# A change to a kernel

A Trainium2 kernel in raw Bass. Each change is traced through the code before it is run; then its result is given, and at the end why.

## The inputs

From the reference program:

~~~python
kernel_name = 'mk_sandwich_d1_jaxref_r8_9dc564'
~~~

The reference program's inputs, by name, type and shape:

~~~text
L0_attn_x: float32 [8, 256, 128]
L0_attn_W_qkv: float32 [128, 384]
L0_attn_b_qkv: float32 [384]
L0_attn_W_out: float32 [128, 128]
L0_attn_b_out: float32 [128]
L0_attn_rel_bias: float32 [257, 16]
L0_ffn_w1_w: float32 [512, 128]
L0_ffn_w1_s: float32 [512]
L0_ffn_w2_w: float32 [512, 128]
L0_ffn_w2_s: float32 [512]
L0_ffn_h1_w: float32 [512, 512]
L0_ffn_h1_s: float32 [512]
L0_ffn_h2_w: float32 [512, 512]
L0_ffn_h2_s: float32 [512]
L0_ffn_w3_w: float32 [128, 512]
L0_ffn_w3_s: float32 [128]
~~~

## The kernel

This version passes the check below. Parts that the changes do not touch are left out, as marked.

~~~python
import concourse.bass as bass
from concourse import mybir
from contextlib import ExitStack
F32 = mybir.dt.float32
F32R = mybir.dt.float32r
I32 = mybir.dt.int32
AX = mybir.AxisListType
ALU = mybir.AluOpType
ACT = mybir.ActivationFunctionType
B, S, D = 8, 256, 128
H, DK = 16, 8
HID = 512
P = 128
EPS = 1e-5
TOK = B * S
NT = TOK // P
TPB = S // P
MAX_REL = 128
REL = 2 * MAX_REL + 1
WIN = P + S
EXT = WIN + P - 1
CH = 512
NCH = TOK // CH
TPC = CH // P
NK = HID // P
PAIRS = H // 2
GROUPS = H // 4
HALF = H // 2
PARTS = 4
KROWS = PARTS * DK
VC = DK + 1
PADS = 128
PRING = 4
W1, W2, W_H1, W_H2, W3 = 0, HID, 2 * HID, 2 * HID + NK * HID, 2 * HID + 2 * NK * HID
WCOLS = W3 + NK * D
WPIECE = 512
def windows(ap, start, step, count, width):
    return bass.AP(tensor=ap.tensor, offset=ap.offset + start, ap=[list(ap.ap[0]), [step, count], [1, width]])
def reverse(ap):
    n = ap.shape[-1]
    return bass.AP(tensor=ap.tensor, offset=ap.offset + n - 1, ap=[list(ap.ap[0]), [-1, n]])
def reverse_rows(ap):
    (row, m), (_, n) = ap.ap[1], ap.ap[2]
    return bass.AP(tensor=ap.tensor, offset=ap.offset + n - 1, ap=[list(ap.ap[0]), [row, m], [-1, n]])
def twice(ap):
    return bass.AP(tensor=ap.tensor, offset=ap.offset, ap=[list(ap.ap[0]), [0, 2], list(ap.ap[1])])
def build(nc, x, wq, wk, wv, bq, bk, bv, wo, bo, ext, ext_max, w1, s1, w2, s2, h1, h1s, h2, h2s, w3, w3s,
          ident_in, out):
    ctx = ExitStack()
    with ctx:
        def sb(name, shape, dt=F32):
            return ctx.enter_context(nc.sbuf_tensor(name, shape, dt))
        def sem(name):
            return ctx.enter_context(nc.semaphore(name))
# ... lines 55 to 70 left out
        z_parts = sb("z_parts", [P, 2, TOK], F32R)
        w_hi = sb("w_hi", [P, WCOLS], F32R)
# ... lines 73 to 83 left out
        g_parts = room[:, 0:2 * NK * TOK].rearrange("p (a k n) -> p a k n", a=2, k=NK)
# ... lines 85 to 105 left out
        w_lo = big[:, 0:WCOLS]
# ... lines 107 to 109 left out
        hs = sb("hs", [P, 4, NK])
        w3s_sb = sb("w3s_sb", [P, 1])
        act_f = ring[:, 0:2 * NK * CH].rearrange("p (a k n) -> p a k n", a=2, k=NK)
        gate = sb("gate", [P, 2, CH])
        y3T = y_and_z[:, 0:CH]
        x_norm = (xn, y_and_z[:, :].rearrange("p (t d) -> p t d", t=TPC))
        st = [ctx.enter_context(nc.psum_tensor(f"st{i}", [P, 2, 2 * S], F32)) for i in range(2)]
        ms = [ctx.enter_context(nc.psum_tensor(f"ms{i}", [P, 2, S], F32)) for i in range(2)]
        pv = ctx.enter_context(nc.psum_tensor("pv", [P, 512], F32))
        misc = ctx.enter_context(nc.psum_tensor("misc", [P, 512], F32))
        bank = [st[0][:, 0, :], st[0][:, 1, :], st[1][:, 0, :], st[1][:, 1, :],
                ms[0][:, :, :].rearrange("p a n -> p (a n)"), ms[1][:, :, :].rearrange("p a n -> p (a n)"),
                pv[:, :], misc[:, :]]
        TBANK, QBANK, KBANK = (0, 4), (1, 5), (2, 7)
        HBANK = ((0, 1, 2, 3), (4, 5, 6, 3))
        q_dram = nc.dram_tensor("q_parts", (2, P, TOK), F32, kind="Internal").ap()
        k_dram = nc.dram_tensor("k_parts", (3, P, TOK), F32, kind="Internal").ap()
# ... lines 127 to 132 left out
        ffn_w_in = [sem(f"ffn_w_in{i}") for i in range(5)]
# ... lines 134 to 157 left out
        ms_read = sem("ms_read")
# ... lines 159 to 163 left out
        oT_set = sem("oT_set")
# ... lines 165 to 169 left out
        y_read = sem("y_read")
# ... lines 171 to 175 left out
        z_hi_set = sem("z_hi_set")
        z_lo_set = sem("z_lo_set")
        w_hi_set = sem("w_hi_set")
        w_lo_set = sem("w_lo_set")
# ... lines 180 to 183 left out
        up_ready = sem("up_ready")
        silu_done = sem("silu_done")
        gate_set = sem("gate_set")
        g_hi_set = sem("g_hi_set")
        g_lo_pool = sem("g_lo_pool")
        g_lo_dve = sem("g_lo_dve")
# ... lines 190 to 205 left out
        def layer_parts(c, i, k):
            if i == 0:
                return a1_parts[:, 0, k, :], a1_parts[:, 1, k, :]
            tok = bass.ds(c * CH, CH)
            return g_parts[:, 0, k, tok], g_parts[:, 1, k, tok]
        ROW_DMAS = PARTS
        PARTS_OUT = 5 * 16
        def load_table(eng, g):
            eng.dma_start(bias_raw[g][:, :, :],
                          bass.AP(tensor=ext.tensor, offset=4 * g * EXT,
                                  ap=[[1, P], [EXT, 4], [1, WIN]])).then_inc(raw_in[g % 2], 16)
        scale = float(1.0 / DK ** 0.5)
        def matrix_of(piece):
            return sum(piece * WPIECE >= at for at in (W2, W_H1, W_H2, W3))
        WPIECES = WCOLS // WPIECE
        PIECES_AT = ((), (0, 1), (), (2,), (3, 4), (5,), (6, 7), (8, 9, 10))
        @block.sync
        def _(sp):
            xv = x.rearrange("(t p) d -> p t d", p=P)
            for c, (dst, src) in enumerate(((ident, ident_in), (wq_sb, wq), (wk_sb, wk), (wv_sb, wv))):
                sp.dma_start(xs[:, c * TPC:(c + 1) * TPC, :], xv[:, c * TPC:(c + 1) * TPC, :]).then_inc(x_in[c], 16)
                sp.dma_start(dst[:, :], src).then_inc(qkv_w_in, 16)
            def load_bias_max(half):
                sp.dma_start(bias_max[:, HALF * half:HALF * (half + 1), :],
                             bass.AP(tensor=ext_max.tensor, offset=HALF * half * EXT,
                                     ap=[[1, P], [EXT, HALF], [1, WIN]])).then_inc(max_bias_in[half], 16)
            load_bias_max(0)
            def store_parts(c):
                tok = slice(c * CH, (c + 1) * CH)
                sp.wait_ge(qk_hi_set, c * 2 + 2)
                sp.dma_start(q_dram[0, :, tok], qk_hi[c][:, 0, :].bitcast(F32)).then_inc(parts_out[c > 0], 16)
                for plane in (0, 2):
                    sp.dma_start(k_dram[plane, :, tok], qk_hi[c][:, 1, :].bitcast(F32)).then_inc(parts_out[c > 0], 16)
                sp.wait_ge(qk_lo_set, c * 2 + 2)
                sp.dma_start(q_dram[1, :, tok], qk_lo[c][:, 0, :].bitcast(F32)).then_inc(parts_out[c > 0], 16)
                sp.dma_start(k_dram[1, :, tok], qk_lo[c][:, 1, :].bitcast(F32)).then_inc(parts_out[c > 0], 16)
            def load_rows(b, par, half):
                for c in range(0, PARTS, 2):
                    r = 2 * 32 * half + DK * c
                    for rows, dram, part in ((q_rows, q_dram, 0), (k_rows, k_dram, c // 2)):
                        src = bass.AP(tensor=dram.tensor, offset=(part * P + half * HALF) * TOK + b * S,
                                      ap=[[H * TOK, 2 * DK], [TOK, HALF], [1, S]])
                        sp.dma_start(rows[r:r + 2 * DK, par, :, :].bitcast(F32), src).then_inc(rows_in[half][par], 16)
            def load_mrow(b, par, half):
                sp.wait_ge(mrow_set, b * 2 + 1 + half)
                r = 64 * half + KROWS
                sp.dma_start(q_rows[r:r + 1, par, :, :].bitcast(F32), mrow[:, half, :].bitcast(F32)).then_inc(mrow_in[half], 16)
            store_parts(0)
            sp.wait_ge(parts_out[0], PARTS_OUT)
            for half in range(2):
                load_rows(0, 0, half)
            load_bias_max(1)
            sp.wait_ge(table_lo_set, 1)
            load_table(sp, 2)
            for half in range(2):
                load_rows(1, 1, half)
            sp.wait_ge(qk_hi_set, NCH * 2)
            sp.wait_ge(qk_lo_set, NCH * 2)
            load_table(sp, 3)
            load_mrow(0, 0, 0)
            for c in range(1, NCH):
                store_parts(c)
            sp.wait_ge(parts_out[1], (NCH - 1) * PARTS_OUT)
            def batch(b, par, more=True, ahead=True):
                load_mrow(b, par, 1)
                if ahead:
                    sp.wait_ge(st_ready, b * PAIRS + PAIRS // 2)
                    load_rows(b + 2, par, 0)
                if more:
                    load_mrow(b + 1, 1 - par, 0)
                if ahead:
                    sp.wait_ge(st_ready, b * PAIRS + PAIRS)
                    load_rows(b + 2, par, 1)
            with sp.Fori(0, (B - 2) // 2) as i:
                batch(i * 2, 0)
                batch(i * 2 + 1, 1)
            batch(B - 2, 0, ahead=False)
            batch(B - 1, 1, more=False, ahead=False)
            ov = out.rearrange("(t p) d -> p t d", p=P)
            for i, (dst, src) in enumerate(((hs[:, 0, :], s1), (hs[:, 1, :], s2), (hs[:, 2, :], h1s), (hs[:, 3, :], h2s),
                                              (w3s_sb[:, :], w3s))):
                sp.dma_start(dst, src).then_inc(scales_in, 16)
            sp.wait_ge(ms_read, B * 2 * PAIRS)
            for i, (at, src) in enumerate(((W1, w1), (W2, w2), (W_H1, h1), (W_H2, h2), (W3, w3))):
                sp.dma_start(w_lo[:, at:at + src.shape[-1]], src).then_inc(ffn_w_in[i], 16)
            with sp.Fori(0, NCH) as c:
                sp.wait_ge(out_set, c + 1)
                sp.dma_start(ov[:, bass.ds(c * TPC, TPC), :], xs[:, bass.ds(c * TPC, TPC), :]).then_inc(out_done, 16)
            sp.wait_ge(out_done, NCH * 16)
        @block.gpsimd
        def _(pool):
            nc.gpsimd.memset(mhalf[:, :], -0.5).then_inc(const_set, 1)
            pool.wait_ge(const_set, 1)
            def inv_std(n, width, at=0):
                pool.wait_ge(var_set, n)
                nc.gpsimd.tensor_tensor(rstd[:, at:at + width], mv[:, at:at + width, 1], mhalf[:, 0:width],
                                        ALU.pow).then_inc(rstd_set, 1)
            for c in range(NCH):
                inv_std(c + 1, TPC, c * TPC)
                if c == 0:
                    nc.gpsimd.memset(vx[:, :, :, DK:VC], 1.0).then_inc(const_set, 1)
            pool.wait_ge(rstd_set, NCH)
            nc.gpsimd.memset(k_rows[KROWS:KROWS + 1, :, :, :].bitcast(F32), 1.0).then_inc(ones_set, 1)
            pool.wait_ge(ones_set, 1)
            r = 64 + KROWS
            nc.gpsimd.memset(k_rows[r:r + 1, :, :, :].bitcast(F32), 1.0).then_inc(ones_set, 1)
            pool.wait_ge(ones_set, 2)
            for g in range(GROUPS):
                pool.wait_ge(table_hi_set, g + 1)
                nc.gpsimd.tensor_tensor(table[:, 1, 4 * g:4 * g + 4, :], reverse_rows(bias_raw[g][:, :, :]),
                                        table[:, 0, 4 * g:4 * g + 4, :].bitcast(F32),
                                        ALU.subtract).then_inc(table_lo_set, 1)
            pool.wait_ge(v_set, NCH)
            def keep_near(b, par):
                nc.gpsimd.tensor_copy(v_near[:, par, :, :, :],
                                      vx[:, bass.ds(b * TPB, TPB), :, :]).then_inc(v_near_set, 1)
            keep_near(0, 0)
            keep_near(1, 1)
            def batch(b, par):
                pool.wait_ge(pv_ready, b * GROUPS + GROUPS)
                keep_near(b + 2, par)
                inv_std(b * 2 + NCH + 1, TPB)
                inv_std(b * 2 + NCH + 2, TPB)
            with pool.Fori(0, (B - 2) // 2) as i:
                batch(i * 2, 0)
                batch(i * 2 + 1, 1)
            for b in (B - 2, B - 1):
                inv_std(b * 2 + NCH + 1, TPB)
                inv_std(b * 2 + NCH + 2, TPB)
            with pool.Fori(0, NCH) as c:
                for k in range(0, NK, 2):
                    pool.wait_ge(g_hi_set, c * NK + (k + 1))
                    tok = bass.ds(c * CH, CH)
                    nc.gpsimd.tensor_tensor(g_parts[:, 1, k, tok], act_f[:, 0, k, :],
                                            g_parts[:, 0, k, tok].bitcast(F32), ALU.subtract).then_inc(g_lo_pool, 1)
            with pool.Fori(0, NCH) as c:
                inv_std(c + NCH + 2 * B + 1, TPC)
        @block.vector
        def _(dve):
            nc.vector.memset(pv[:, :], 0.0).then_inc(psum_zeroed, 1)
            held = [0]
            def hold(semaphore, value):
                dve.wait_ge(semaphore, value)
                if not isinstance(value, int):
                    held[0] += 1
                    nc.vector.memset(pad[0:1, held[0] % PADS:held[0] % PADS + 1], 0.0)
            def moments(src, tiles, base, at=0):
                for t in range(tiles):
                    last = nc.vector.bn_stats(stats[:, t, :], src(t))
                last.then_inc(dve_order, 1)
                hold(dve_order, base + 1)
                for t in range(tiles):
                    last = nc.vector.bn_aggr(mv[:, at + t, :], stats[:, t, :])
                last.then_inc(dve_order, 1)
                dve.wait_ge(dve_order, base + 2)
                var = mv[:, at:at + tiles, 1]
                nc.vector.tensor_scalar(var, var, EPS, None, ALU.add).then_inc(var_set, 1)
            def normalize(dst, src, t, at=0):
                return nc.vector.tensor_scalar(dst, src, mv[:, at + t, 0:1], rstd[:, at + t:at + t + 1],
                                               ALU.subtract, ALU.mult)
            def x_moments(c):
                dve.wait_ge(x_in[c], 16)
                moments(lambda t: xs[:, c * TPC + t, :], TPC, c * 2, c * TPC)
            def x_normalize(c):
                dve.wait_ge(rstd_set, c + 1)
                if c >= 2:
                    dve.wait_ge(xnT_ready, c - 1)
                for t in range(TPC):
                    last = normalize(x_norm[c % 2][:, t, :], xs[:, c * TPC + t, :], t, c * TPC)
                last.then_inc(xn_set, 1)
# ... lines 376 to 380 left out
            dve.wait_ge(qkv_w_in, 112)
            nc.vector.tensor_scalar(bq_sb[:, 0:1], bq_sb[:, 0:1], scale, None, ALU.mult).then_inc(bq_scaled, 1)
            x_moments(3)
            nc.vector.tensor_copy(identr[:, :], ident[:, :]).then_inc(identr_set, 1)
            for c in range(NCH):
                if c + 2 < NCH:
# ... lines 387 to 398 left out
            def maxima(b, s):
                for it in range(TPB):
                    hold(ms_ready, b * (2 * PAIRS) + (2 * s + it + 1))
                    for k in range(2):
                        h = 2 * s + k
                        col = P - it * P
                        last = nc.vector.tensor_tensor_reduce(
                            out=ms[it][:, k, :], in0=ms[it][:, k, :], in1=reverse(bias_max[:, h, WIN - S - col:WIN - col]), scale=1.0,
                            scalar=-3.4e38, op0=ALU.add, op1=ALU.max, accum_out=mx[:, it, h:h + 1])
                    last.then_inc(ms_read, 1)
            base = 2 * NCH
            def weigh(b, it):
                dve.wait_ge(o_ready, b * TPB + it + 1)
                heads = misc[:, :].rearrange("p (h c) -> p h c", h=H)
                n = b * 6 + base + 1 + it
                nc.vector.reciprocal(rsum[:, :], heads[:, :, DK]).then_inc(dve_order, 1)
                dve.wait_ge(dve_order, n)
                nc.vector.tensor_tensor(
                    on[:, it, :].rearrange("p (h d) -> p h d", h=H), heads[:, :, 0:DK],
                    rsum[:, :].rearrange("p (h o) -> p h o", o=1).broadcast_to((P, H, DK)),
                    ALU.mult).then_inc(on_set, 1)
            dve.wait_ge(out_w_in, 32)
            def attn_moments(b):
                dve.wait_ge(y_ready, b + 1)
                nc.vector.tensor_tensor(y[:, :, :], misc[:, 0:TPB * D].rearrange("p (t d) -> p t d", t=TPB),
                                        bo_bc[:, :].rearrange("p (o d) -> p o d", o=1).broadcast_to((P, TPB, D)),
                                        ALU.add).then_inc(y_read, 1)
                hold(y_read, b + 1)
                moments(lambda t: y[:, t, :], TPB, b * 6 + base + 2)
            def residual(b, tile):
                dve.wait_ge(rstd_set, b * 2 + NCH + 1)
                for t in range(TPB):
                    last = normalize(y[:, t, :], y[:, t, :], t)
                last.then_inc(y_norm, 1)
                dve.wait_ge(y_norm, b + 1)
                xb = xs[:, bass.ds(b * TPB, TPB), :] if not isinstance(b, int) else xs[:, TPB * b:TPB * b + TPB, :]
                nc.vector.tensor_tensor(xb, xb, y[:, :, :], ALU.add).then_inc(x1_set, 1)
                hold(x1_set, b + 1)
                moments(lambda t: xs[:, bass.ds(b * TPB + t, 1), :].rearrange("p o d -> p (o d)"), TPB,
                        b * 6 + base + 4)
            def second_norm(b):
                dve.wait_ge(rstd_set, b * 2 + NCH + 2)
                if not (isinstance(b, int) and b == 0):
                    dve.wait_ge(zT_ready, b)
                for t in range(TPB):
                    last = normalize(z[:, t, :], xs[:, bass.ds(b * TPB + t, 1), :].rearrange("p o d -> p (o d)"), t)
                last.then_inc(z_set, 1)
            def z_low(b):
                dve.wait_ge(z_hi_set, b + 1)
                tok = bass.ds(b * S, S)
                nc.vector.tensor_tensor(z_parts[:, 1, tok], misc[:, 0:S], z_parts[:, 0, tok].bitcast(F32),
                                        ALU.subtract).then_inc(z_lo_set, 1)
            def weights_low(piece):
                cols = slice(piece * WPIECE, (piece + 1) * WPIECE)
                dve.wait_ge(w_hi_set, piece + 1)
                nc.vector.tensor_tensor(w_lo[:, cols], w_lo[:, cols], w_hi[:, cols].bitcast(F32),
                                        ALU.subtract).then_inc(w_lo_set, 1)
                dve.wait_ge(w_lo_set, piece + 1)
                nc.vector.tensor_reduce(w_low_max[:, piece:piece + 1], w_lo[:, cols], AX.X, ALU.max,
                                        apply_absolute_value=True).then_inc(w_low_max_set, 1)
            for s in range(PAIRS):
                dve.wait_ge(max_bias_in[s // (PAIRS // 2)], 16)
                maxima(0, s)
            def batch(b, par, post=True, more=True):
                for s in range(PAIRS):
                    if not more:
                        for piece in PIECES_AT[s]:
                            weights_low(piece)
                    if post:
                        if s in (2, 3):
                            weigh(b - 1, s - 2)
                        if s == 5:
                            attn_moments(b - 1)
                        if s == 6:
                            residual(b - 1, None)
                    if more:
                        maxima(b + 1, s)
                    if post and s == 6:
                        second_norm(b - 1)
                    if post and s == 7:
                        z_low(b - 1)
            batch(0, 0, post=False)
            with dve.Fori(0, (B - 2) // 2) as i:
                batch(i * 2 + 1, 1)
                batch(i * 2 + 2, 0)
            batch(B - 1, 1, more=False)
            dve.wait_ge(w_low_max_set, WPIECES)
            nc.vector.tensor_reduce(w_low_top[:, :], w_low_max[:, :], AX.X, ALU.max).then_inc(w_low_top_set, 1)
            weigh(B - 1, 0)
            weigh(B - 1, 1)
            attn_moments(B - 1)
            residual(B - 1, None)
            second_norm(B - 1)
            z_low(B - 1)
            dve.wait_ge(w_low_row, 1)
            nc.vector.tensor_reduce(w_low_any[:, :], bank[0][0:1, 0:P], AX.X, ALU.max).then_inc(w_low_any_set, 1)
            dve.wait_ge(scales_in, 80)
            def gates(c, first=False):
                def low(k):
                    dve.wait_ge(g_hi_set, c * NK + (k + 1))
                    tok = bass.ds(c * CH, CH)
                    nc.vector.tensor_tensor(g_parts[:, 1, k, tok], act_f[:, 0, k, :],
                                            g_parts[:, 0, k, tok].bitcast(F32), ALU.subtract).then_inc(g_lo_dve, 1)
                for k in range(NK):
                    dve.wait_ge(silu_done, c * NK + (k + 1))
                    if not first:
                        if k % 2 == 0:
                            dve.wait_ge(g_lo_pool, c * (NK // 2) + (k // 2 - NK // 2 + 1))
                        else:
                            hold(g_lo_dve, c * (NK // 2) + (k // 2 - NK // 2 + 1))
                    nc.vector.scalar_tensor_tensor(
                        out=act_f[:, 0, k, :], in0=bank[2 * k + 1], scalar=hs[:, 1, k:k + 1],
                        in1=gate[:, k % 2, :], op0=ALU.mult, op1=ALU.mult).then_inc(gate_set, 1)
                    if k == 2:
                        low(1)
                low(3)
            gates(0, first=True)
            with dve.Fori(1, NCH) as c:
                gates(c)
            base3 = base + 6 * B
            def layer_low(c, i):
                for k in range(NK):
                    dve.wait_ge((a1_hi_set, a2_hi_set)[i], c * NK + (k + 1))
                    hi, lo = layer_parts(c, i, k)
                    nc.vector.tensor_tensor(lo, act_f[:, i, k, :], hi.bitcast(F32),
                                            ALU.subtract).then_inc((a1_lo_set, a2_lo_set)[i], 1)
            def last_norm(c):
                dve.wait_ge(y3_set, c + 1)
                moments(lambda t: xn[:, t, :], TPC, c * 2 + base3)
                dve.wait_ge(rstd_set, c + (NCH + 2 * B + 1))
                for t in range(TPC):
                    last = normalize(xn[:, t, :], xn[:, t, :], t)
                last.then_inc(y3_norm, 1)
                dve.wait_ge(y3_norm, c + 1)
                xc = xs[:, bass.ds(c * TPC, TPC), :]
                nc.vector.tensor_tensor(xc, xc, xn[:, :, :], ALU.add).then_inc(out_set, 1)
            layer_low(0, 0)
            layer_low(0, 1)
# ... lines 537 to 542 left out
        def _(act):
            for dst, src in ((bq_sb[:, 0:1], bq), (bq_sb[:, 1:2], bk), (bv_bc, bv.broadcast_to((P, D)))):
                act.dma_start(dst[:, :], src).then_inc(qkv_w_in, 16)
            for dst, src in ((wo_sb, wo), (bo_bc, bo.broadcast_to((P, D)))):
                act.dma_start(dst[:, :], src).then_inc(out_w_in, 16)
            act.wait_ge(qkv_w_in, 112)
            for g in range(2):
                load_table(act, g)
            def keep_xT(c):
                act.wait_ge(xnT_ready, c + 1)
                if c > 0:
                    act.wait_ge(v_ready, c)
                nc.scalar.copy(xT[:, :], bank[TBANK[c % 2]]).then_inc(xT_set, 1)
            def table_high(g):
                act.wait_ge(raw_in[g % 2], 16 * (g // 2 + 1))
                nc.scalar.copy(table[:, 0, 4 * g:4 * g + 4, :], reverse_rows(bias_raw[g][:, :, :])).then_inc(table_hi_set, 1)
            keep_xT(0)
            act.wait_ge(bq_scaled, 1)
            for c in range(NCH):
                if c >= 2:
                    act.wait_ge(qk_lo_set, (c - 1) * 2)
                for i, (ready, banks) in enumerate(((q_ready, QBANK), (k_ready, KBANK))):
                    act.wait_ge(ready, c + 1)
                    nc.scalar.activation(qk_f[:, c % 2, i, :], bank[banks[c % 2]], ACT.Identity,
                                         bias=bq_sb[:, i:i + 1], scale=scale if i == 0 else 1.0).then_inc(qk_f_set, 1)
                if c + 1 < NCH:
                    keep_xT(c + 1)
                for i in range(2):
                    act.wait_ge(qk_f_set, c * 2 + (i + 1))
                    nc.scalar.copy(qk_hi[c][:, i, :], qk_f[:, c % 2, i, :]).then_inc(qk_hi_set, 1)
                if c < 2:
                    table_high(c)
            for g in (2, 3):
                table_high(g)
            def minus_max(b, half):
                act.wait_ge(mT_ready, b * 2 + 1 + half)
                if not (isinstance(b, int) and b == 0):
                    act.wait_ge(mrow_in[half], b * 16)
                nc.scalar.mul(mrow[:, half, :], misc[0:HALF, 0:S], -1.0).then_inc(mrow_set, 1)
            def probabilities(b, s, first=False):
                act.wait_ge(st_ready, b * PAIRS + (s + 1))
                if not (first and s < PRING):
                    act.wait_ge(pv_ready, b * GROUPS + ((s - PRING) // 2 + 1))
                nc.scalar.activation(probs[:, s % PRING, :, :, :].rearrange("p k j n -> p (k j n)"),
                                     st[s % 2][:, :, :].rearrange("p k n -> p (k n)"), ACT.Exp).then_inc(exp_done, 1)
            def keep_weighted(b, par, g):
                act.wait_ge(pv_ready, b * GROUPS + (g + 1))
                nc.scalar.copy(oT[:, par, g, :], pv[:, 0:S]).then_inc(oT_set, 1)
            def keep_onT(b):
                act.wait_ge(onT_ready, b + 1)
                nc.scalar.copy(onT[:, :], misc[:, 0:S]).then_inc(onT_set, 1)
            def keep_zT(b):
                act.wait_ge(zT_ready, b + 1)
                nc.scalar.copy(z_parts[:, 0, bass.ds(b * S, S)], misc[:, 0:S]).then_inc(z_hi_set, 1)
            def weights_high(piece):
                act.wait_ge(ffn_w_in[matrix_of(piece)], 16)
                cols = slice(piece * WPIECE, (piece + 1) * WPIECE)
                nc.scalar.copy(w_hi[:, cols], w_lo[:, cols]).then_inc(w_hi_set, 1)
            minus_max(0, 0)
            act.wait_ge(table_lo_set, GROUPS - 1)
            def batch(b, par, first=False, more=True):
                for s in range(PAIRS):
                    if s == 1:
                        minus_max(b, 1)
                    if s == 4 and not first:
                        keep_onT(b - 1)
                    if s == 6 and more:
                        minus_max(b + 1, 0)
                    if not more:
                        for piece in PIECES_AT[s]:
                            weights_high(piece)
                    if s == 7 and not first:
                        keep_zT(b - 1)
                    probabilities(b, s, first)
                    if s == 0 and not first:
                        keep_weighted(b - 1, 1 - par, GROUPS - 1)
                    if first and s == 2:
                        act.wait_ge(table_lo_set, GROUPS)
                    if s >= 2 and s % 2 == 0:
                        keep_weighted(b, par, s // 2 - 1)
            batch(0, 0, first=True)
            with act.Fori(0, (B - 2) // 2) as i:
                batch(i * 2 + 1, 1)
                batch(i * 2 + 2, 0)
            batch(B - 1, 1, more=False)
            keep_weighted(B - 1, 1, GROUPS - 1)
            keep_onT(B - 1)
            keep_zT(B - 1)
            act.wait_ge(scales_in, 80)
            def gates(c, first=False):
                def high(k):
                    act.wait_ge(gate_set, c * NK + (k + 1))
                    nc.scalar.copy(g_parts[:, 0, k, bass.ds(c * CH, CH)], act_f[:, 0, k, :]).then_inc(g_hi_set, 1)
                for k in range(NK):
                    act.wait_ge(up_ready, c * NK + (k + 1))
                    if not (first and k < 2):
                        act.wait_ge(gate_set, c * NK + (k - 1))
                    nc.scalar.activation(gate[:, k % 2, :], bank[2 * k], ACT.Silu,
                                         scale=hs[:, 0, k:k + 1]).then_inc(silu_done, 1)
                    if k > 0:
                        high(k - 1)
                high(NK - 1)
            gates(0, first=True)
            with act.Fori(1, NCH) as c:
                gates(c)
            def layer(c, i, first=False):
                ready, done, hi_set, lo_set = ((a1_ready, a1_set, a1_hi_set, a1_lo_set),
                                               (a2_ready, a2_set, a2_hi_set, a2_lo_set))[i]
                for k in range(NK):
                    act.wait_ge(ready, c * NK + (k + 1))
                    if not first:
                        act.wait_ge(lo_set, c * NK + (k - NK + 1))
                    nc.scalar.activation(act_f[:, i, k, :], bank[HBANK[i][k]], ACT.Gelu,
                                         scale=hs[:, 2 + i, k:k + 1]).then_inc(done, 1)
                    act.wait_ge(done, c * NK + (k + 1))
                    nc.scalar.copy(layer_parts(c, i, k)[0], act_f[:, i, k, :]).then_inc(hi_set, 1)
            def keep_y3T(c):
                act.wait_ge(y3_ready, c + 1)
                nc.scalar.mul(y3T[:, :], bank[7], w3s_sb[:, 0:1]).then_inc(y3T_set, 1)
            def keep_y3(c, first=False):
                act.wait_ge(y3_back, c + 1)
                if not first:
                    act.wait_ge(out_set, c)
                nc.scalar.copy(xn[:, :, :].rearrange("p t d -> p (t d)"), bank[7]).then_inc(y3_set, 1)
            act.wait_ge(g_lo_pool, NCH * NK // 2)
            act.wait_ge(g_lo_dve, NCH * NK // 2)
            layer(0, 0, first=True)
            layer(0, 1, first=True)
# ... lines 671 to 682 left out
        def _(pe):
            mm = nc.tensor.matmul
            pe.wait_ge(qkv_w_in, 112)
            def x_T(c):
                pe.wait_ge(xn_set, c + 1)
                if c >= 2:
                    pe.wait_ge(xT_set, c - 1)
                for t in range(TPC):
                    last = nc.tensor.transpose(bank[TBANK[c % 2]][:, t * P:(t + 1) * P], x_norm[c % 2][:, t, :],
                                               ident[:, :])
                last.then_inc(xnT_ready, 1)
# ... lines 694 to 708 left out
            def rows(r, par, h, extra):
                r0 = 64 * (h // HALF)
                return r[r0:r0 + KROWS + extra, par, h % HALF, :]
# ... lines 712 to 722 left out
            def maxima_T(b, half):
                pe.wait_ge(ms_read, b * (2 * PAIRS) + PAIRS * (half + 1))
                for it in range(TPB):
                    last = mm(misc[0:HALF, it * P:(it + 1) * P], mx[:, it, half * HALF:(half + 1) * HALF],
                              ident[:, :], start=True, stop=True)
                last.then_inc(mT_ready, 1)
# ... lines 729 to 745 left out
            def weighted(b, par, g, first=False):
                pe.wait_ge(exp_done, b * PAIRS + (2 * g + 2))
                if g == 0:
                    pe.wait_ge(v_near_set, b + 1)
                if not (first and g == 0):
                    pe.wait_ge(oT_set, b * GROUPS + g)
                for j, jt in enumerate((1, 0)):
                    for r in range(4):
                        h = 4 * g + r
                        last = mm(pv[32 * r:32 * r + VC, 0:S], v_near[:, par, jt, h, :],
                                  probs[:, (2 * g + r // 2) % PRING, r % 2, j, :], start=(j == 0), stop=(j == 1))
                last.then_inc(pv_ready, 1)
            def back(b, par, it):
                if it == 0:
                    pe.wait_ge(oT_set, b * GROUPS + GROUPS)
                else:
                    pe.wait_ge(on_set, b * TPB + it)
                for g in range(GROUPS):
                    last = nc.tensor.transpose(misc[:, g * P:(g + 1) * P], oT[:, par, g, it * P:(it + 1) * P],
                                               ident[:, :])
                last.then_inc(o_ready, 1)
            def heads_T(b):
                pe.wait_ge(on_set, b * TPB + TPB)
                for it in range(TPB):
                    last = nc.tensor.transpose(misc[:, it * P:(it + 1) * P], on[:, it, :], ident[:, :])
                last.then_inc(onT_ready, 1)
            def project(b):
                pe.wait_ge(onT_set, b + 1)
                for it in range(TPB):
                    last = mm(misc[:, it * P:(it + 1) * P], onT[:, it * P:(it + 1) * P], wo_sb[:, :],
                              start=True, stop=True)
                last.then_inc(y_ready, 1)
            def norm_T(b):
                pe.wait_ge(z_set, b + 1)
                for it in range(TPB):
                    last = nc.tensor.transpose(misc[:, it * P:(it + 1) * P], z[:, it, :], ident[:, :])
                last.then_inc(zT_ready, 1)
# ... lines 783 to 792 left out
            def batch(b, par, first=False, more=True):
                for s in range(PAIRS):
                    if more:
                        max_scores(b + 1, 1 - par, s)
                    if s == 1:
                        if not more:
                            pe.wait_ge(z_lo_set, b - 1)
                        if first:
                            pe.wait_ge(mrow_set, 1)
                        else:
                            pe.wait_ge(oT_set, b * GROUPS)
                        maxima_T(b, 1)
                    if s == 7 and not first:
                        if more:
                            pe.wait_ge(mrow_set, b * 2 + 3)
                        else:
                            pe.wait_ge(y_read, b)
                        norm_T(b - 1)
                    scores(b, par, s, first)
                    if s == 0 and not first:
                        weighted(b - 1, 1 - par, GROUPS - 1)
                    if s >= 2 and s % 2 == 0:
                        weighted(b, par, s // 2 - 1, first)
                    if s == 1 and not first:
                        pe.wait_ge(mrow_set, b * 2 + 2)
                        back(b - 1, 1 - par, 0)
                    if s == 2 and not first:
                        back(b - 1, 1 - par, 1)
                    if s == 3 and not first:
                        heads_T(b - 1)
                    if s == 4 and not first:
                        project(b - 1)
                    if s == 5 and more:
                        if first:
                            pe.wait_ge(mrow_set, 2)
                        else:
                            pe.wait_ge(y_read, b)
                        maxima_T(b + 1, 0)
            batch(0, 0, first=True)
            with pe.Fori(0, (B - 2) // 2) as i:
                batch(i * 2 + 1, 1)
                batch(i * 2 + 2, 0)
            batch(B - 1, 1, more=False)
            weighted(B - 1, 1, GROUPS - 1)
            pe.wait_ge(z_lo_set, B - 1)
            back(B - 1, 1, 0)
            back(B - 1, 1, 1)
            heads_T(B - 1)
            project(B - 1)
            pe.wait_ge(y_read, B)
            norm_T(B - 1)
            pe.wait_ge(w_low_top_set, 1)
            pe.wait_ge(exp_done, B * PAIRS)
            mm(bank[0][0:1, 0:P], w_low_top[:, :], ident[:, :], start=True, stop=True).then_inc(w_low_row, 1)
            def product(o, weight, x, exact, first=True, last=True):
                hi, lo = x
                w = w_hi[:, weight]
                mm(o, w, hi, start=first, stop=False)
                done = mm(o, w, lo, start=False, stop=last and exact)
                if not exact:
                    mm(o, w_lo[:, weight], hi.bitcast(F32), start=False, stop=False)
                    done = mm(o, w_lo[:, weight], lo.bitcast(F32), start=False, stop=last)
                return done
            def columns(at, j, k, width):
                return slice(at + j * width + k * P, at + j * width + (k + 1) * P)
            def gates(c, exact, first=False):
                zc = [z_parts[:, a, bass.ds(c * CH, CH)] for a in range(2)]
                for k in range(NK):
                    if not first:
                        pe.wait_ge(gate_set, c * NK + (k - NK + 1))
                    product(bank[2 * k], columns(W1, 0, k, HID), zc, exact)
                    product(bank[2 * k + 1], columns(W2, 0, k, HID), zc, exact).then_inc(up_ready, 1)
            def layer1(c, exact, first=False):
                for k in range(NK):
                    if not first:
                        if k < 3:
                            pe.wait_ge(a1_set, c * NK + (k - NK + 1))
                        else:
                            pe.wait_ge(a2_set, c * NK)
                    for j in range(NK):
                        last = product(bank[HBANK[0][k]], columns(W_H1, j, k, HID), layer_parts(c, 1, j), exact,
                                       first=(j == 0), last=(j == NK - 1))
                    last.then_inc(a1_ready, 1)
            def layer2(c, exact, first=False):
                for k in range(NK):
                    if not first and k < 3:
                        pe.wait_ge(a2_set, c * NK + (k - NK + 1))
                    for j in range(NK):
                        if k == 0:
                            pe.wait_ge(a1_lo_set, c * NK + (j + 1))
                        last = product(bank[HBANK[1][k]], columns(W_H2, j, k, HID), layer_parts(c, 0, j), exact,
                                       first=(j == 0), last=(j == NK - 1))
                    last.then_inc(a2_ready, 1)
            def layer3(c, exact, first=False):
                if not first:
                    pe.wait_ge(y3_set, c)
                for j in range(NK):
                    pe.wait_ge(a2_lo_set, c * NK + (j + 1))
                    last = product(bank[7], columns(W3, j, 0, D), layer_parts(c, 1, j), exact,
                                       first=(j == 0), last=(j == NK - 1))
                last.then_inc(y3_ready, 1)
            def tokens_back(c):
                pe.wait_ge(y3T_set, c + 1)
                for t in range(TPC):
                    last = nc.tensor.transpose(bank[7][:, t * P:(t + 1) * P], y3T[:, t * P:(t + 1) * P], ident[:, :])
                last.then_inc(y3_back, 1)
            def ffn(exact):
                gates(0, exact, first=True)
                with pe.Fori(1, NCH) as c:
                    gates(c, exact)
                pe.wait_ge(gate_set, NCH * NK)
                pe.wait_ge(g_hi_set, NCH * NK)
                pe.wait_ge(g_lo_pool, NCH * NK // 2)
                pe.wait_ge(g_lo_dve, NCH * NK // 2)
                layer1(0, exact, first=True)
                layer2(0, exact, first=True)
                layer1(1, exact)
                layer3(0, exact, first=True)
                layer2(1, exact)
                tokens_back(0)
                with pe.Fori(2, NCH) as c:
                    layer1(c, exact)
                    layer3(c - 1, exact)
                    layer2(c, exact)
                    tokens_back(c - 1)
                layer3(NCH - 1, exact)
                tokens_back(NCH - 1)
            pe.wait_ge(w_hi_set, WPIECES)
            pe.wait_ge(ms_read, B * 2 * PAIRS)
            pe.wait_ge(oT_set, B * GROUPS)
            pe.wait_ge(z_hi_set, B)
            pe.wait_ge(z_lo_set, B)
            pe.wait_ge(w_low_any_set, 1)
            some_low = pe.value_load(w_low_any[0:1, 0:1].bitcast(I32))
            with pe.If(some_low != 0):
                ffn(exact=False)
            with pe.Else():
                ffn(exact=True)
    return nc
def kernel(**inputs):
    import numpy as np
# ... lines 934 to 950 left out
        "w1": a["ffn_w1_w"].T, "s1": tiles(a["ffn_w1_s"]), "w2": a["ffn_w2_w"].T, "s2": tiles(a["ffn_w2_s"]),
        "h1": weights(a["ffn_h1_w"]), "h1s": tiles(a["ffn_h1_s"]),
        "h2": weights(a["ffn_h2_w"]), "h2s": tiles(a["ffn_h2_s"]),
# ... lines 954 to 958 left out
    args = [nc.dram_tensor(k, v.shape, mybir.dt.from_np(v.dtype), kind="ExternalInput").ap() for k, v in arrays.items()]
    out = nc.dram_tensor("out", (TOK, D), F32, kind="ExternalOutput").ap()
# ... lines 961 to 964 left out
~~~

## The check

Each version is built for the chip and then run in the instruction-level simulator with its race detector on. The run must end, and the outputs must be finite and agree with the reference within bounds. A version can fail by a data race, a semaphore race, a deadlock, NaN or inf, wrong values, a read of memory that it has not written, or a refusal by the build. The simulator fills memory that was never written with NaN and refuses most reads of bytes that still belong to an earlier tile.

## Change 1, to the kernel above

~~~diff
--- before.py
+++ after.py
@@ -218,7 +218,9 @@
         def matrix_of(piece):
             return sum(piece * WPIECE >= at for at in (W2, W_H1, W_H2, W3))
         WPIECES = WCOLS // WPIECE
-        PIECES_AT = ((), (0, 1), (), (2,), (3, 4), (5,), (6, 7), (8, 9, 10))
+        HIGH_AT = ((0, 1), (2,), (3,), (4, 5), (6,), (7,), (8, 9), (10,))
+        LOW_AT = ((), (0, 1), (2,), (3,), (4, 5), (6,), (7,), (8,))
+        GBANK = ((0, 1), (2, 3), (4, 5), (6, 1))
         @block.sync
         def _(sp):
             xv = x.rearrange("(t p) d -> p t d", p=P)
@@ -280,14 +282,20 @@
                 batch(i * 2, 0)
                 batch(i * 2 + 1, 1)
             batch(B - 2, 0, ahead=False)
+            matrices = ((W1, w1), (W2, w2), (W_H1, h1), (W_H2, h2), (W3, w3))
+            def load_weights(which):
+                for i in which:
+                    at, src = matrices[i]
+                    sp.dma_start(w_lo[:, at:at + src.shape[-1]], src).then_inc(ffn_w_in[i], 16)
+            sp.wait_ge(ms_read, (B - 1) * 2 * PAIRS + PAIRS)
+            load_weights((0, 1, 2))
             batch(B - 1, 1, more=False, ahead=False)
             ov = out.rearrange("(t p) d -> p t d", p=P)
             for i, (dst, src) in enumerate(((hs[:, 0, :], s1), (hs[:, 1, :], s2), (hs[:, 2, :], h1s), (hs[:, 3, :], h2s),
                                               (w3s_sb[:, :], w3s))):
                 sp.dma_start(dst, src).then_inc(scales_in, 16)
             sp.wait_ge(ms_read, B * 2 * PAIRS)
-            for i, (at, src) in enumerate(((W1, w1), (W2, w2), (W_H1, h1), (W_H2, h2), (W3, w3))):
-                sp.dma_start(w_lo[:, at:at + src.shape[-1]], src).then_inc(ffn_w_in[i], 16)
+            load_weights((3, 4))
             with sp.Fori(0, NCH) as c:
                 sp.wait_ge(out_set, c + 1)
                 sp.dma_start(ov[:, bass.ds(c * TPC, TPC), :], xs[:, bass.ds(c * TPC, TPC), :]).then_inc(out_done, 16)
@@ -329,15 +337,29 @@
             with pool.Fori(0, (B - 2) // 2) as i:
                 batch(i * 2, 0)
                 batch(i * 2 + 1, 1)
-            for b in (B - 2, B - 1):
-                inv_std(b * 2 + NCH + 1, TPB)
-                inv_std(b * 2 + NCH + 2, TPB)
-            with pool.Fori(0, NCH) as c:
+            def weights_low(pieces):
+                for piece in pieces:
+                    cols = slice(piece * WPIECE, (piece + 1) * WPIECE)
+                    pool.wait_ge(w_hi_set, piece + 1)
+                    nc.gpsimd.tensor_tensor(w_lo[:, cols], w_lo[:, cols], w_hi[:, cols].bitcast(F32),
+                                            ALU.subtract).then_inc(w_lo_set, 1)
+            def gate_low(c):
                 for k in range(0, NK, 2):
                     pool.wait_ge(g_hi_set, c * NK + (k + 1))
-                    tok = bass.ds(c * CH, CH)
+                    tok = slice(c * CH, (c + 1) * CH)
                     nc.gpsimd.tensor_tensor(g_parts[:, 1, k, tok], act_f[:, 0, k, :],
                                             g_parts[:, 0, k, tok].bitcast(F32), ALU.subtract).then_inc(g_lo_pool, 1)
+            weights_low(range(0, 7))
+            inv_std((B - 2) * 2 + NCH + 1, TPB)
+            weights_low(range(7, 8))
+            inv_std((B - 2) * 2 + NCH + 2, TPB)
+            weights_low(range(8, WPIECES))
+            gate_low(0)
+            gate_low(1)
+            inv_std((B - 1) * 2 + NCH + 1, TPB)
+            inv_std((B - 1) * 2 + NCH + 2, TPB)
+            gate_low(2)
+            gate_low(3)
             with pool.Fori(0, NCH) as c:
                 inv_std(c + NCH + 2 * B + 1, TPC)
         @block.vector
@@ -450,9 +472,6 @@
                                         ALU.subtract).then_inc(z_lo_set, 1)
             def weights_low(piece):
                 cols = slice(piece * WPIECE, (piece + 1) * WPIECE)
-                dve.wait_ge(w_hi_set, piece + 1)
-                nc.vector.tensor_tensor(w_lo[:, cols], w_lo[:, cols], w_hi[:, cols].bitcast(F32),
-                                        ALU.subtract).then_inc(w_lo_set, 1)
                 dve.wait_ge(w_lo_set, piece + 1)
                 nc.vector.tensor_reduce(w_low_max[:, piece:piece + 1], w_lo[:, cols], AX.X, ALU.max,
                                         apply_absolute_value=True).then_inc(w_low_max_set, 1)
@@ -462,7 +481,7 @@
             def batch(b, par, post=True, more=True):
                 for s in range(PAIRS):
                     if not more:
-                        for piece in PIECES_AT[s]:
+                        for piece in LOW_AT[s]:
                             weights_low(piece)
                     if post:
                         if s in (2, 3):
@@ -482,39 +501,39 @@
                 batch(i * 2 + 1, 1)
                 batch(i * 2 + 2, 0)
             batch(B - 1, 1, more=False)
+            for piece in range(LOW_AT[-1][-1] + 1, WPIECES):
+                weights_low(piece)
             dve.wait_ge(w_low_max_set, WPIECES)
             nc.vector.tensor_reduce(w_low_top[:, :], w_low_max[:, :], AX.X, ALU.max).then_inc(w_low_top_set, 1)
             weigh(B - 1, 0)
-            weigh(B - 1, 1)
-            attn_moments(B - 1)
-            residual(B - 1, None)
-            second_norm(B - 1)
-            z_low(B - 1)
             dve.wait_ge(w_low_row, 1)
             nc.vector.tensor_reduce(w_low_any[:, :], bank[0][0:1, 0:P], AX.X, ALU.max).then_inc(w_low_any_set, 1)
+            weigh(B - 1, 1)
             dve.wait_ge(scales_in, 80)
-            def gates(c, first=False):
+            def gates(c):
                 def low(k):
                     dve.wait_ge(g_hi_set, c * NK + (k + 1))
-                    tok = bass.ds(c * CH, CH)
+                    tok = slice(c * CH, (c + 1) * CH)
                     nc.vector.tensor_tensor(g_parts[:, 1, k, tok], act_f[:, 0, k, :],
                                             g_parts[:, 0, k, tok].bitcast(F32), ALU.subtract).then_inc(g_lo_dve, 1)
                 for k in range(NK):
                     dve.wait_ge(silu_done, c * NK + (k + 1))
-                    if not first:
-                        if k % 2 == 0:
-                            dve.wait_ge(g_lo_pool, c * (NK // 2) + (k // 2 - NK // 2 + 1))
-                        else:
-                            hold(g_lo_dve, c * (NK // 2) + (k // 2 - NK // 2 + 1))
+                    if c > 0:
+                        dve.wait_ge((g_lo_pool, g_lo_dve)[k % 2], (c - 1) * (NK // 2) + k // 2 + 1)
                     nc.vector.scalar_tensor_tensor(
-                        out=act_f[:, 0, k, :], in0=bank[2 * k + 1], scalar=hs[:, 1, k:k + 1],
+                        out=act_f[:, 0, k, :], in0=bank[GBANK[k][1]], scalar=hs[:, 1, k:k + 1],
                         in1=gate[:, k % 2, :], op0=ALU.mult, op1=ALU.mult).then_inc(gate_set, 1)
                     if k == 2:
                         low(1)
                 low(3)
-            gates(0, first=True)
-            with dve.Fori(1, NCH) as c:
-                gates(c)
+            gates(0)
+            gates(1)
+            attn_moments(B - 1)
+            residual(B - 1, None)
+            gates(2)
+            second_norm(B - 1)
+            z_low(B - 1)
+            gates(3)
             base3 = base + 6 * B
             def layer_low(c, i):
                 for k in range(NK):
@@ -609,7 +628,7 @@
                     if s == 6 and more:
                         minus_max(b + 1, 0)
                     if not more:
-                        for piece in PIECES_AT[s]:
+                        for piece in HIGH_AT[s]:
                             weights_high(piece)
                     if s == 7 and not first:
                         keep_zT(b - 1)
@@ -626,25 +645,26 @@
                 batch(i * 2 + 2, 0)
             batch(B - 1, 1, more=False)
             keep_weighted(B - 1, 1, GROUPS - 1)
-            keep_onT(B - 1)
-            keep_zT(B - 1)
             act.wait_ge(scales_in, 80)
-            def gates(c, first=False):
+            def gates(c):
                 def high(k):
                     act.wait_ge(gate_set, c * NK + (k + 1))
-                    nc.scalar.copy(g_parts[:, 0, k, bass.ds(c * CH, CH)], act_f[:, 0, k, :]).then_inc(g_hi_set, 1)
+                    nc.scalar.copy(g_parts[:, 0, k, c * CH:(c + 1) * CH], act_f[:, 0, k, :]).then_inc(g_hi_set, 1)
                 for k in range(NK):
                     act.wait_ge(up_ready, c * NK + (k + 1))
-                    if not (first and k < 2):
+                    if c * NK + k >= 2:
                         act.wait_ge(gate_set, c * NK + (k - 1))
-                    nc.scalar.activation(gate[:, k % 2, :], bank[2 * k], ACT.Silu,
+                    nc.scalar.activation(gate[:, k % 2, :], bank[GBANK[k][0]], ACT.Silu,
                                          scale=hs[:, 0, k:k + 1]).then_inc(silu_done, 1)
                     if k > 0:
                         high(k - 1)
                 high(NK - 1)
-            gates(0, first=True)
-            with act.Fori(1, NCH) as c:
-                gates(c)
+            gates(0)
+            keep_onT(B - 1)
+            gates(1)
+            gates(2)
+            keep_zT(B - 1)
+            gates(3)
             def layer(c, i, first=False):
                 ready, done, hi_set, lo_set = ((a1_ready, a1_set, a1_hi_set, a1_lo_set),
                                                (a2_ready, a2_set, a2_hi_set, a2_lo_set))[i]
@@ -836,14 +856,10 @@
             weighted(B - 1, 1, GROUPS - 1)
             pe.wait_ge(z_lo_set, B - 1)
             back(B - 1, 1, 0)
-            back(B - 1, 1, 1)
-            heads_T(B - 1)
-            project(B - 1)
-            pe.wait_ge(y_read, B)
-            norm_T(B - 1)
             pe.wait_ge(w_low_top_set, 1)
             pe.wait_ge(exp_done, B * PAIRS)
             mm(bank[0][0:1, 0:P], w_low_top[:, :], ident[:, :], start=True, stop=True).then_inc(w_low_row, 1)
+            back(B - 1, 1, 1)
             def product(o, weight, x, exact, first=True, last=True):
                 hi, lo = x
                 w = w_hi[:, weight]
@@ -855,14 +871,21 @@
                 return done
             def columns(at, j, k, width):
                 return slice(at + j * width + k * P, at + j * width + (k + 1) * P)
-            def gates(c, exact, first=False):
-                zc = [z_parts[:, a, bass.ds(c * CH, CH)] for a in range(2)]
+            def gates(c, exact):
+                zc = [z_parts[:, a, c * CH:(c + 1) * CH] for a in range(2)]
                 for k in range(NK):
-                    if not first:
-                        pe.wait_ge(gate_set, c * NK + (k - NK + 1))
-                    product(bank[2 * k], columns(W1, 0, k, HID), zc, exact)
-                    product(bank[2 * k + 1], columns(W2, 0, k, HID), zc, exact).then_inc(up_ready, 1)
+                    if c > 0:
+                        pe.wait_ge(gate_set, (c - 1) * NK + k + 1)
+                    product(bank[GBANK[k][0]], columns(W1, 0, k, HID), zc, exact)
+                    if k == 0 and c > 0:
+                        pe.wait_ge(gate_set, c * NK)
+                    if k == NK - 1:
+                        pe.wait_ge(gate_set, c * NK + 1)
+                    product(bank[GBANK[k][1]], columns(W2, 0, k, HID), zc, exact).then_inc(up_ready, 1)
             def layer1(c, exact, first=False):
+                pe.wait_ge(g_hi_set, c * NK + NK)
+                pe.wait_ge(g_lo_pool, c * (NK // 2) + NK // 2)
+                pe.wait_ge(g_lo_dve, c * (NK // 2) + NK // 2)
                 for k in range(NK):
                     if not first:
                         if k < 3:
@@ -897,13 +920,17 @@
                     last = nc.tensor.transpose(bank[7][:, t * P:(t + 1) * P], y3T[:, t * P:(t + 1) * P], ident[:, :])
                 last.then_inc(y3_back, 1)
             def ffn(exact):
-                gates(0, exact, first=True)
-                with pe.Fori(1, NCH) as c:
-                    gates(c, exact)
+                gates(0, exact)
+                heads_T(B - 1)
+                gates(1, exact)
+                project(B - 1)
+                gates(2, exact)
+                pe.wait_ge(y_read, B)
+                norm_T(B - 1)
+                pe.wait_ge(z_hi_set, B)
+                pe.wait_ge(z_lo_set, B)
+                gates(3, exact)
                 pe.wait_ge(gate_set, NCH * NK)
-                pe.wait_ge(g_hi_set, NCH * NK)
-                pe.wait_ge(g_lo_pool, NCH * NK // 2)
-                pe.wait_ge(g_lo_dve, NCH * NK // 2)
                 layer1(0, exact, first=True)
                 layer2(0, exact, first=True)
                 layer1(1, exact)
@@ -918,10 +945,7 @@
                 layer3(NCH - 1, exact)
                 tokens_back(NCH - 1)
             pe.wait_ge(w_hi_set, WPIECES)
-            pe.wait_ge(ms_read, B * 2 * PAIRS)
-            pe.wait_ge(oT_set, B * GROUPS)
-            pe.wait_ge(z_hi_set, B)
-            pe.wait_ge(z_lo_set, B)
+            pe.wait_ge(w_lo_set, WPIECES)
             pe.wait_ge(w_low_any_set, 1)
             some_low = pe.value_load(w_low_any[0:1, 0:1].bitcast(I32))
             with pe.If(some_low != 0):
~~~

### Trace

1. Hunks in order.
 - Constants: `HIGH_AT`, `LOW_AT` and `GBANK` replace `PIECES_AT`.
 - SP: loads W1, W2 and H1 into `w_lo` once `ms_read` reaches 120; H2 and W3 stay at 128.
 - Pool: takes over the `w_lo` subtraction and unrolls `gate_low` around the last `inv_std` calls.
 - DVE: keeps only the max of each piece; its tail for batch 7 is interleaved with four unrolled `gates`.
 - ACT: new piece places, `GBANK` banks, `keep_onT` and `keep_zT` between gates.
 - PE: the `w_low_row` matmul moves ahead of `back(B-1,1,1)`. `heads_T`, `project` and `norm_T` move into `ffn`, the gates use `GBANK`, and the `g_*` waits move into `layer1`.

2. Early load: does it overwrite bias rows still in use? W_H1=1024 and W_H2=3072, so three matrices fill `w_lo` columns 0..3071. DVE computes `maxima(7, s)` in batch 6, two `ms_read` per s. The value 7*16+8=120 means s=0..3 are finished, heads 0..7. At WIN=384 these are 8*384=3072 columns. The placement of `bias_max` inside `big` is left out; if it starts at column 0, the split is exact. The other matrices wait for 128.

3. Does the new SP wait stall? SP batch 6 ends with `load_mrow(7,0,0)`, needing `mrow_set` 15. That follows `maxima_T(7,0)`, which itself needs `ms_read` 120. The new wait adds nothing to the chain.

4. Pieces: `matrix_of` gives 0, 1, 2 for 2-5, 3 for 6-9 and 4 for 10. `HIGH_AT` lists 0..10 once each. `LOW_AT` lists 0..8, and the loop after the batch starts at 9 and ends at 10. All 11 are covered. For every piece, the DMA is followed by the ACT copy (`w_hi_set`), the Pool subtraction (`w_lo_set`), then the DVE reduce, each behind a wait. The GpSimd operands are all SBUF, so its lack of PSUM access is no obstacle.

5. Can Pool and DVE lock each other in batch 7?
 - Pool does pieces 0..6, then needs `var_set` 17. DVE at s=5 reduces piece 6, then runs `attn_moments(6)`, which supplies it.
 - At s=6 DVE needs piece 7, which Pool does after the first `inv_std`. `residual(6)` then feeds the second one.
 - At s=7 DVE needs piece 8, after that second `inv_std`; ACT copied it at s=6.
 - Piece 6 is copied by ACT at s=4 and needs SP past `load_mrow(7,1,1)`, `mrow_set` 16, which ACT supplies at s=1 before its piece of that step.
 - DVE s=4 needs 4 and 5, ACT s=3; DVE s=3 needs 3, ACT s=2.
 No cycle appears.

6. The low-part test: PE does `back(7,1,0)`, waits `w_low_top_set` and `exp_done` 64, and writes bank 0. DVE sets the top before `weigh(7,0)`, reads bank 0, then does `weigh(7,1)`. PE's `back(7,1,1)` needs `on_set` 15, which `weigh(7,0)` gives before the bank 0 read. It writes bank 7 while DVE may read bank 0, so the banks differ. `dve_order` still counts weigh, weigh, moments, moments: 51, 52, then up to 56; gates do not touch it.

7. Removed PE waits. `ms_read` 128 is awaited in `maxima_T(7,1)`. `oT_set` 32 is awaited in `back(7,1,0)`, which frees bank 6. `z_lo_set` 7 is awaited before that; each `z_low` waits for `z_hi_set`, so tokens 0..1791 are ready. Gates 0..2 read tokens below 1536. `z_hi_set` 8 and `z_lo_set` 8 precede `gates(3)`.

8. `GBANK` reuse, bank 1 used twice per c.
 - c=0: k=0 writes banks 0 and 1. k=3 writes bank 6, waits `gate_set` 1, then writes bank 1, whose DVE read is that first gate.
 - c=1: k=0 waits 1 and writes bank 0, then waits 4 before bank 1, last read by the fourth gate. k=1 waits 2, k=2 waits 3. k=3 waits 4, then 5 before bank 1.
 - c=3: k=0 waits 9, then 12; k=3 waits 12, then 13.
 ACT's reads of banks 0, 2, 4 and 6 end before `silu_done`, which DVE awaits before `gate_set`. Gate 13 needs only `up_ready` 13, issued at k=0, so PE does not wait on itself. Bank 7 is untouched by gates.

9. The interleaved tail in bank 7.
 - `heads_T(7)` waits `on_set` 16, after the DVE reads.
 - ACT `keep_onT(7)` follows its `gates(0)`; `project` waits `onT_set` 8.
 - PE needs `gate_set` 5 inside `gates(1)`, which needs ACT past `keep_onT`. `heads_T` is already issued by then.
 - DVE `attn_moments(7)` after `gates(1)` needs `y_ready` 8. PE issues `project` after `gates(1)`, whose last wait is 5.
 - `norm_T(7)` waits `y_read` 8 and `z_set` 8, ACT copies after `gates(2)`, and DVE `z_low` waits `z_hi_set` 8.
 Every reuse of the bank has a wait.

10. Pool around that tail: `gate_low(1)` needs `g_hi_set` 7, from ACT `gates(1)`, which DVE `gates(1)` serves before `attn_moments`. Then `var_set` 19 and 20 come from `attn_moments` and `residual`. DVE `gates(2)` needs `g_lo_pool` 3 and 4, both from `gate_low(1)`. `second_norm(7)` needs `rstd_set` 20, before `gate_low(2)`. `gates(3)` needs `g_lo_pool` 5 and 6, from `gate_low(2)`. No cycle.

11. Buffers. A new `act_f[:,0,k]` write waits for the low part of the previous c, which itself waited for the ACT copy. `gate[k%2]` at index n waits for `gate_set` n-1, so the reader of n-2 is finished. `layer1(c)` waits for 4c+4, 2c+2 and 2c+2, exactly the parts of tokens c. ACT still awaits all low parts before writing `act_f` in `layer`. `gate_set` 16 still precedes bank 0..3 reuse in `layer1(0)`.

12. Do `g_parts` or `act_f` overlay something the late tail still reads (`on`, `onT`, `y`, `wo_sb`)? The declarations in lines 73 to 83 and 85 to 105 are left out. `act_f` takes 4096 columns of `ring`, the size of four `probs` slots (2*2*256 each), last read by PE before its gates. `y3T` uses `y_and_z` only after the gates. The rest stays unseen.

13. Weighing: no printed wait is missing or unreachable, and each bank has an ordered owner. The riskiest new access is the second use of bank 1, closed by `pe.wait_ge(gate_set, c * NK)` and `pe.wait_ge(gate_set, c * NK + 1)`. The early load over `bias_max` is next, closed by `sp.wait_ge(ms_read, (B - 1) * 2 * PAIRS + PAIRS)` given the unseen placement. The forecast is a pass, with the hidden overlays as the remaining doubt.

Verdict before the run: it passes the check (chance of passing: 82 in 100).

### Result

The version passed the check.

## Why change 1 passed

A near version deadlocked:

~~~text
DeadlockException: Deadlock detected!
simulate(): machine quiescent with 30 timeline(s) still parked — deadlock:
  core 0 I-1026: parked on SemWait { wait: SyncWait { sync_type: semaphore, id: 166, ant_name: Some("w_lo_set"), wait_mode: sem_ge_imm, wait_value: Some(7), wait_reg: None }, receive_overhead_ns: 7 }
  core 0 I-1669: parked on SemWait { wait: SyncWait { sync_type: semaphore, id: 162, ant_name: Some("zT_ready"), wait_mode: sem_ge_imm, wait_value: Some(7), wait_reg: None }, receive_overhead_ns: 8 }
[cut]
~~~

From that version to this one:

~~~diff
--- before.py
+++ after.py
@@ -350,7 +350,7 @@
                     nc.gpsimd.tensor_tensor(g_parts[:, 1, k, tok], act_f[:, 0, k, :],
                                             g_parts[:, 0, k, tok].bitcast(F32), ALU.subtract).then_inc(g_lo_pool, 1)
-            weights_low(range(0, 6))
+            weights_low(range(0, 7))
             inv_std((B - 2) * 2 + NCH + 1, TPB)
-            weights_low(range(6, 8))
+            weights_low(range(7, 8))
             inv_std((B - 2) * 2 + NCH + 2, TPB)
             weights_low(range(8, WPIECES))
~~~

The easiest place to break is the new Pool to DVE exchange in batch 7. On DVE, `LOW_AT[5]` is `(6,)`, so at s=5 `weights_low(6)` waits for `w_lo_set` 7 before `attn_moments(6)`. Only those moments raise `var_set` to 17, which Pool's `inv_std((B - 2) * 2 + NCH + 1, TPB)` awaits. Pool must therefore subtract seven pieces first, and `weights_low(range(0, 7))` does.

The near version used `range(0, 6)`. Pool raised `w_lo_set` to 6 and blocked on `var_set` 17, while DVE blocked on `w_lo_set` 7. The message shows that second wait as I-1026. I-1669, on `zT_ready` 7, is likely ACT's `keep_zT(6)`, downstream: `norm_T(6)` needs `z_set` 7, which DVE never reaches. Pool's own wait falls in the cut part.

The next steps also close. At s=6 DVE needs `w_lo_set` 8, which Pool reaches after the first `inv_std`. `residual(6)` then gives `var_set` 18, and piece 8 follows for s=7. Piece 6 itself has its ACT copy at s=4.

The deciding rule comes from the code: in-order queues must not each hold back the increment the other awaits. The message confirms it for the near version.

On a chip. No chip run of this version is shown, and a pass in the simulator leaves that open.

The trace in hindsight. The forecast was right. Step 5 decided it: Pool does pieces 0..6 before it needs `var_set` 17, and DVE reduces piece 6 before it supplies that value. One slip: step 3 says batch 6 ends with "`load_mrow(7,0,0)`", but `batch(B - 2, 0, ahead=False)` calls `load_mrow(b + 1, 1 - par, 0)`, which is `load_mrow(7,1,0)`. The awaited `mrow_set` 15 is as stated. Step 2 rested on the unprinted placement of `bias_max` in `big`, and step 12 on the unprinted overlays. The pass settles both doubts for the simulator only.

To carry over. When part of a loop's work moves to another engine that also waits on the first engine's later results, list both queues in order and count the increments each issues before each wait, since one piece placed on the wrong side of a wait can close a cycle.
